# A change to a kernel

A Trainium2 kernel in raw Bass for eight cores. Each change is traced through the code before it is run; then its result is given, and at the end why.

## The inputs

The reference program's inputs, by name, type and shape, before any split over the cores:

~~~text
L0_attn_x: float32 [8, 2048, 1024]
L0_attn_Wq: float32 [1024, 1024]
L0_attn_Wk: float32 [1024, 1024]
L0_attn_Wv: float32 [1024, 1024]
L0_attn_Wo: float32 [1024, 1024]
L0_attn_Wd: float32 [1, 1024]
L0_attn_bd: float32 [1]
L0_attn_out_scale: float32 [1]
L0_ffn_kernel: float32 [1024, 1024]
L0_ffn_bias: float32 [1024]
L0_ffn_a: float32 [1024, 16]
L0_ffn_b: float32 [16, 1024]
L1_attn_W_write: float32 [1024, 1024]
L1_attn_W_read: float32 [1024, 1024]
L1_attn_decay: float32 []
L1_attn_log_alpha: float32 []
L1_ffn_W1: float32 [4096, 1024]
L1_ffn_b1: float32 [4096]
L1_ffn_W2: float32 [1024, 4096]
L1_ffn_b2: float32 [1024]
~~~

## The kernel

This version passes the check below. Parts that the changes do not touch are left out, as marked.

~~~python
import numpy as np
import ml_dtypes
import concourse.bass as bass
import concourse.mybir as mybir
from concourse.bass_utils import run_bass_kernel_spmd
F32 = mybir.dt.float32
BF16 = mybir.dt.bfloat16
FP8 = mybir.dt.float8e4
AF = mybir.ActivationFunctionType
ALU = mybir.AluOpType
AX = mybir.AxisListType
D = 1024
# ... lines 13 to 16 left out
NCH = 16
DFF = 4096
# ... lines 19 to 27 left out
S_RX, S_CT, S_B1, S_IN = 0, 16, 80, 112
S_N = 128
class Waits:
    def __init__(self, eng):
        self.eng, self.had = eng, {}
    def wait_ge(self, sem, value):
        if value > self.had.get(sem.name, 0):
            self.had[sem.name] = value
            self.eng.wait_ge(sem, value)
SCORE0 = [(j, i) for j in range(NT) for i in range(4 * j, NCH)]
SCORE1 = [(j, i) for j in range(NT) for i in range(4 * j + 4)]
S0_AT = {g: n + 1 for n, g in enumerate(SCORE0)}
S1_AT = {g: n + 1 for n, g in enumerate(SCORE1)}
MASK_TRI = {n: 1 + sum(i - 4 * j < 4 for j, i in SCORE0[:n]) for n, (j, i) in enumerate(SCORE0) if i - 4 * j < 4}
PASSES = [(0, 0, 7), (0, 1, 8), (1, 1, 7), (1, 0, 7)]
def ffn1_steps():
    out = []
    for n in range(7):
        out += [("p1", n)] + ([("r12", n - 1), ("p7", n - 1)] if n else []) + [("side", 2 * n), ("p5", n), ("p2", n)]
        out += ([("p4", n - 1)] if n else []) + [("side", 2 * n + 1), ("p6", n), ("p3", n)]
# ... lines 48 to 53 stand in the diff
    m = k = p = r = 0
    for e, (_, _, how) in enumerate(PASSES):
        if how == 8:
            for f in range(16):
                for th in range(2):
                    m, r = m + 1, r + 1
                    F1_AT[e, f, th], RELU_AT[e, f, th] = m, r
        else:
            for step, n in F1_STEPS:
                if step[0] == "p":
                    m += 1
                    F1_AT[e, step, n] = m
                if step in ("p1", "p5", "p6"):
                    k += 1
                    KEEP_AT[e, {"p1": 0, "p5": 2, "p6": 1}[step], n] = k
                if step in ("p7", "p2", "p3"):
                    p += 1
                    PLUS_AT[e, {"p7": 2, "p2": 0, "p3": 1}[step], n] = p
                if step in ("r12", "p7", "p2", "p4"):
                    r += 1
                    RELU_AT[(e,) + {"r12": (n, 1), "p7": (n + 8, 1), "p2": (n, 0), "p4": (n + 8, 0)}[step]] = r
# ... lines 75 to 98 left out
def build_nc():
# ... lines 100 to 109 left out
    kern = din("kern", [D, D])
    b0_in = din("b0", [1, D])
    aT_in = din("aT", [16, D])
    bm_in = din("bm", [16, D])
# ... lines 114 to 117 left out
    b2_in = din("b2", [1, D])
    small_in = din("small", [128, S_N])
    tabF = din("tabF", [128, 2048])
    negT = din("negT", [128, 1024], BF16)
# ... lines 122 to 131 left out
    def sb(name, shape, dt):
        return held_until_end(nc.sbuf_tensor(name, shape, dt))
    def sem(name):
        return held_until_end(nc.semaphore(name))
    def sems(name, n):
        return [sem(f"{name}{k}") for k in range(n)]
    XN = sb("XN", [128, NC8 * CH], BF16)
    V = sb("V", [128, NCH * 1024], BF16)
    R = [sb(f"R{k}", [128, 8192], BF16) for k in range(6)]
    P = sb("P", [128, NCH * 512], BF16)
    XR = sb("XR", [128, 4096], F32)
    ident = sb("identS", [128, 128], BF16)
    MC = sb("MC", [128, 1024], F32)
    MS, CV = MC[:, 0:512], MC[:, 512:1024]
    b2r = sb("b2r", [128, 1024], F32)
    xnat = sb("xnat", [128, 2048], BF16)
    small = sb("smallS", [128, S_N], F32)
    col = sb("col", [128, 208], F32)
    A8 = sb("A8", [128, 1024], FP8)
    pb = [held_until_end(nc.psum_tensor(f"pb{k}", [128, 512], F32)) for k in range(8)]
    pbB = [b.ap().bitcast(BF16) for b in pb]
    Rf = [r.ap().bitcast(F32) for r in R]
    R8 = [r.ap().bitcast(FP8) for r in R]
    PF = P.ap().bitcast(F32)
# ... lines 156 to 161 left out
    c_eps, c_eld, c_mh = cols(), cols(), cols()
    st = [cols(12) for _ in range(2)]
# ... lines 164 to 167 left out
    nm = [cols() for _ in range(3)]
    logit = cols(16)
    ldt = cols(16)
    ld = cols(16)
    wsum = small[:, S_CT:S_CT + 64]
    wmx = cols(5)
    wmr = cols()
    r0, s0 = cols(), cols()
# ... lines 176 to 178 left out
    eg, gam, lg, alp = cols(), cols(), cols(), cols()
    rx = cols(16)
    osc = small[:, S_IN + 1:S_IN + 2]
    ldb_c = [cols(16), logit, ldt]
# ... lines 183 to 191 left out
    def rows(w, k, n=1):
        if n == 1:
            return bass.AP(w.tensor, k * 128 * D, [[D, 128], [1, D]])
        return bass.AP(w.tensor, k * 128 * D, [[D, 128], [128 * D, n], [1, D]])
    def spread(w):
        return bass.AP(w.tensor, 0, [[0, 128], [1, D]])
    def wsq(r, k, a, n):
        return r[:, k * 1024 + a:k * 1024 + a + n]
    xr = [XR[:, 1024 * k:1024 * k + 1024] for k in range(4)]
    xna = [xnat[:, 0:1024], xnat[:, 1024:2048]]
    wdr = PF[:, 0:1024]
    wdj = P[:, 6144:7168]
    Wvo, Wf, G = R[2], R[2], R[5]
    Wp = XR.ap().bitcast(BF16)
    kqf = [Rf[3][:, 0:2048], Rf[3][:, 2048:4096], Rf[4][:, 0:2048], Rf[4][:, 2048:4096]]
    aTs = xnat[0:16, 0:1024]
    bms = xnat[0:16, 1024:2048]
    ngm = A8.ap().bitcast(BF16)
    mask = [Rf[0][:, 512 * k:512 * k + 512] for k in range(3)]
    Bc = Rf[0][:, 1536:2048]
    DT = Rf[0][:, 2048:2560]
    b0r = Rf[0][:, 2560:3584]
    NG = R[0][:, 7168:7680]
    g_sb = R[1][:, 0:4096]
    slot4 = [Rf[3][:, 1024 * k:1024 * k + 1024] for k in range(4)]
# ... lines 217 to 222 stand in the diff
        return P[:, i * 512 + a:i * 512 + a + n]
    stage = st_slot + [MC[:, :], b2r[:, :], slot4[4], slot4[5], Rf[2][:, 3072:4096]]
    w1k = R8[5].rearrange("p (q k c) -> p q k c", q=4, k=4)
    w2k = R8[0].rearrange("p (h k c) -> p h k c", h=2, k=4)
    def unit_place(u):
        n, blk = u % 16, u // 32
        k, i = divmod(n, 4)
        if u // 16 % 2 == 0:
            h, dc = i // 2, k + 4 * (i % 2)
            src = bass.AP(W1T.tensor, 128 * dc * DFF + 2048 * blk + 1024 * h, [[DFF, 128], [1, 1024]])
            return src, R8[5][:, 8192 * h + 1024 * dc:8192 * h + 1024 * dc + 1024]
        f = 2 * k + i % 2 + 8 * (i // 2)
        return rows(W2T, 16 * blk + f), R8[0][:, 1024 * f:1024 * f + 1024]
    def w1_piece(name, k):
        at = {"A11": 0, "A12": 1, "A21": 2, "S3": 2, "A22": 3}
        if name in at:
            return w1k[:, at[name], k, :]
        a = 4096 * {"S1": 0, "S2": 1, "S4": 2}[name] + 1024 * k
        return R8[2][:, a:a + 1024]
    def w2_piece(name, k):
        at = {"B11": (0, 0), "B12": (0, 512), "T3": (0, 512), "B21": (1, 0), "B22": (1, 512)}
        if name in at:
# ... lines 245 to 255 left out
    b1h = small[:, S_B1:S_B1 + NF]
    yrow = [slot4[c % 8] for c in range(NCH)]
# ... lines 258 to 265 left out
    d_small, d_ident, d_wd, d_b2, d_tab1, d_lora = (sem(f"d_{k}") for k in ("small", "ident", "wd", "b2", "tab1", "lora"))
    d_wvo = sems("d_wvo", 8)
    d_x = sems("d_x", 4)
    d_wp, d_qk = sems("d_wp", 2), sems("d_qk", 2)
    d_kn = sems("d_kn", 4)
    d_tab0, d_b0, d_bn, d_thr = sem("d_tab0"), sem("d_b0"), sem("d_bn"), sem("d_thr")
    d_st = sems("d_st", 4)
    d_turn = sems("d_turn", 2)
    d_res = sems("d_res", 6)
    d_ys = sems("d_ys", 6)
    d_unit = sems("d_unit", 9)
    d_yl = sems("d_yl", 8)
# ... lines 278 to 291 stand in the diff
    p_max, p_b0, p_b2, p_thr = (sem(f"p_{k}") for k in ("max", "b0", "b2", "thr"))
    def sum_done(w, blk, name, k):
# ... lines 294 to 299 stand in the diff
        return sum_done("w1", PASSES[e][1], name, k)
    def w2_ready(e, name, k):
        if e == 3:
            return d_get[3 if name in ("T1", "T2", "T4") else 2], 64
        return sum_done("w2", PASSES[e][1], name, k)
    def turned(c):
# ... lines 306 to 308 left out
    bank = {}
    def tensor(t):
# ... lines 311 to 313 left out
        def take(name, sem, value):
            b = ring[0] % 8
            ring[0] += 1
            if held[b]:
                w.wait_ge(*held[b])
            held[b] = (sem, value)
            bank[name] = b
            return b
        def turn(c):
            b = take(("turn", c), a_land, c + 1)
            o = xna[c % 2]
            w.wait_ge(v_nm, c + 1)
# ... lines 326 to 328 left out
            i.then_inc(m_turn, 1)
        for dc in range(8):
            take(("wvo", dc, 0), a_wvo, dc + 1)
        for k in range(8):
            w.wait_ge(d_wvo[k], 32)
            for dc in range(8):
                i = t.matmul(pb[dc][:, :], wsq(R[0], k, dc * 128, 128), wsq(R[1], k, 0, 512),
                             start=(k == 0), stop=(k == 7))
                if k == 7:
                    i.then_inc(m_wvo, 1)
        for dc in range(8):
            b = take(("wvo", dc, 1), a_wvo, 9 + dc)
            for k in range(8):
                i = t.matmul(pb[b][:, :], wsq(R[0], k, dc * 128, 128), wsq(R[1], k, 512, 512),
                             start=(k == 0), stop=(k == 7))
            i.then_inc(m_wvo, 1)
            if dc == 5:
                turn(0)
        turn(1)
        for c in range(NCH):
            if c + 2 < NCH:
                turn(c + 2)
            for hf in range(2):
                b = take(("v0", c, hf), a_v0, 2 * c + hf + 1)
                w.wait_ge(a_land, c + 1)
                for dc in range(8):
                    w.wait_ge(a_wvo, dc + 1 + 8 * hf)
# ... lines 356 to 383 stand in the diff
        gproj(0)
        for j in range(NT):
            for i_ in range(4 * j, NCH):
# ... lines 387 to 396 stand in the diff
                    for hf in range(2):
                        b = take(("lora", dc, hf), v_wf, 2 * dc + hf + 1)
                        w.wait_ge(d_lora, 32)
                        t.matmul(pb[b][:, :], aTs[:, dc * 128:(dc + 1) * 128], bms[:, hf * 512:hf * 512 + 512],
                                 start=True, stop=True).then_inc(m_lora, 1)
            for m in range(4):
                c = 4 * j + m
                bs = [take(("o0", c, hf), v_o0, 2 * c + hf + 1) for hf in range(2)]
                for hf in range(2):
                    for d in range(8):
                        w.wait_ge(v_wf, 2 * d + hf + 1)
                        t.matmul(pb[bs[hf]][:, :], xn(d, 128 * c, 128), wsq(Wf, d, hf * 512, 512),
                                 start=(d == 0), stop=False)
                    for i_ in range(c, NCH):
                        w.wait_ge(v_p0, S0_AT[j, i_])
                        w.wait_ge(a_v0, 2 * i_ + hf + 1)
                        i = t.matmul(pb[bs[hf]][:, :], pt(i_, 128 * m, 128), vc(i_, hf),
                                     start=False, stop=(i_ == NCH - 1))
                    i.then_inc(m_o0, 1)
            if j + 1 < NT:
                gproj(j + 1)
            for c in range(4 * j, 4 * j + 4):
                for hf in range(2):
# ... lines 420 to 426 stand in the diff
            for i_ in range(4 * j + 4):
                k = i_ - 4 * j
                off = 128 * k if k > 0 else 0
                b = take(("s1", j, i_), v_p1, S1_AT[j, i_])
                w.wait_ge(v_pad, 8)
                for ec in range(8):
                    i = t.matmul(pb[b][:, 0:TS - off], xkey(ec, i_), xn(ec, TS * j + off, TS - off),
                                 start=(ec == 0), stop=(ec == 7))
                i.then_inc(m_s1, 1)
            for m in range(4):
                c = 4 * j + m
                for hf in range(2):
                    b = take(("pv", c, hf), v_pv, 2 * c + hf + 1)
                    for i_ in range(c + 1):
                        w.wait_ge(v_p1, S1_AT[j, i_])
                        w.wait_ge(a_v1, 2 * i_ + hf + 1)
                        i = t.matmul(pb[b][:, :], pt(i_, 128 * m, 128), vc(i_, hf), start=(i_ == 0), stop=(i_ == c))
                    i.then_inc(m_pv, 1)
        def f1_product(e, b, name, n, rhs, first, last):
            for k in range(4):
                w.wait_ge(*w1_ready(e, name, k))
                i = t.matmul(pb[b][:, :], w1_piece(name, k)[:, 128 * n:128 * n + 128], rhs[:, k, :],
                             start=(first and k == 0), stop=(k == 3), skip_group_check=not (first and last))
            i.then_inc(m_f1, 1)
        def f1_seven(e, p):
            X, Y, Z = {}, {}, {}
# ... lines 453 to 478 left out
        def f1_eight(e, p):
            for f in range(16):
                for th in range(2):
                    b = take(("f1", e, f, th), a_relu, RELU_AT[e, f, th])
                    for dc in range(8):
                        w.wait_ge(*w1_ready(e, "A11", dc % 4))
# ... lines 485 to 488 left out
        def f2(e):
            at = 28 * e
            where = {}
            for u, k in F2_STEPS:
                first, last = k in F2_OPENS, k in F2_ENDS
# ... lines 494 to 497 left out
                else:
                    before = {"Y3": "Y5", "X6": "X1", "X7": "X6", "X4": "X7"}[k]
                    w.wait_ge(v_y, at + F2_AT[u, before])
                b = where[u, x]
                hn, wn = F2_WHAT[k]
                for f in range(8):
                    if hn:
                        w.wait_ge(v_hs, 16 * e + HS_AT[u, hn])
                        lhs = hs[hn][:, 128 * f:128 * f + 128]
                    else:
                        th, kh = {"X1": (0, 0), "Z2": (0, 1), "X4": (1, 1)}[k]
                        w.wait_ge(*h_ready(e, 8 * kh + f, u // 2))
                        lhs = Hv[:, 8 * kh + f, 256 * u + 128 * th:256 * u + 128 * th + 128]
# ... lines 511 to 520 left out
    def vector(v):
        w = Waits(v)
        def ln_stats(n, buf):
            a, b = n % 2, n % 3
            w.wait_ge(v_ag, n - 1)
            v.bn_stats(st[a][:, 0:6], buf[:, 0:512]).then_inc(v_st, 1)
        def ln_stats2(n, buf):
            a, b = n % 2, n % 3
            v.bn_stats(st[a][:, 6:12], buf[:, 512:1024]).then_inc(v_st, 1)
            w.wait_ge(v_st, 2 * n + 2)
            v.bn_aggr(mv[b], st[a]).then_inc(v_ag, 1)
        def ln_norm(n, buf):
            b = n % 3
            w.wait_ge(a_ln, 2 * n + 2)
            v.tensor_scalar(xna[n % 2], buf, mv[b][:, 0:1], rs[b], ALU.subtract, ALU.mult).then_inc(v_nm, 1)
# ... lines 536 to 539 left out
        def ln0_b(c):
            w.wait_ge(m_turn, c - 1)
            w.wait_ge(v_lgt, c - 1)
            ln_norm(c, xr[c % 4])
            w.wait_ge(d_wd, 16)
            w.wait_ge(v_nm, c + 1)
            w.wait_ge(v_lgt, c)
            v.scalar_tensor_tensor(wdj, xna[c % 2], 1.0, wdr, ALU.mult, ALU.mult,
                                   accum_out=logit[:, c:c + 1]).then_inc(v_lgt, 1)
        v.memset(c_eps, EPS_LN)
# ... lines 550 to 555 stand in the diff
        for c in range(3):
            ln0_a(c + 1)
            ln0_b(c)
        for c in range(NCH):
            if c + 4 < NCH:
# ... lines 561 to 594 stand in the diff
            j, i = SCORE0[n]
            k = i - 4 * j
            m, wd, u0 = n % 3, 128 * (k + 1), 384 - 128 * k
            w.wait_ge(d_tab0, 32)
            w.wait_ge(v_p0, n - 2)
            v.scalar_tensor_tensor(mask[m][:, 0:wd], DT[:, u0:u0 + wd], ld[:, i:i + 1], NG[:, u0:u0 + wd],
# ... lines 601 to 609 stand in the diff
            while begun[0] - ended[0] > lag:
                u = ended[0]
                ended[0] += 1
                w.wait_ge(a_unit, u + 1)
                for a in after:
                    w.wait_ge(*a)
                v.tensor_scalar(unit_place(u)[1], stage[UNIT_SLOT[u]], 2.0 * QUN, QUN, ALU.min, ALU.subtract,
# ... lines 617 to 622 left out
        def weight_sums(g, n, *after):
            rule, piece = (W1_RULE, w1_piece) if g[0] == "w1" else (W2_RULE, w2_piece)
            while n and todo[g] and SUM_UNIT[g] + 4 * todo[g][0][1] + 3 < ended[0]:
# ... lines 626 to 632 left out
                v.tensor_tensor(piece(name, k), piece(x, k), piece(y, k), ALU.add if op == "+" else ALU.subtract,
                                saturate=False).then_inc(v_sum[g], 1)
                n -= 1
        def x_sum(p, n, *after):
# ... lines 637 to 642 left out
            v.tensor_tensor(Xs[:, n - 1], x, y, ALU.subtract).then_inc(v_xs, 1)
        for j in range(NT):
            for i in range(4 * j, NCH):
                n, k = S0_AT[j, i] - 1, i - 4 * j
                wd = 128 * (k + 1) if k < 4 else 512
                mask_tri(n + 2)
                w.wait_ge(m_s0, n + 1)
# ... lines 650 to 655 stand in the diff
                        w.wait_ge(m_lora, 2 * dc + hf + 1)
                        w.wait_ge(v_kq, 2 * (dc // 2) + 2)
                        w.wait_ge(m_v0, 32)
                        v.tensor_tensor(wsq(Wf, dc, hf * 512, 512), pb[bank["lora", dc, hf]][:, :],
                                        kqf[dc // 2][:, (dc % 2) * 1024 + hf * 512:(dc % 2) * 1024 + hf * 512 + 512],
                                        ALU.add).then_inc(v_wf, 1)
            for m in range(4):
                c = 4 * j + m
                n, buf = NCH + c, rbuf[c]
                for hf in range(2):
# ... lines 666 to 668 left out
                    v.tensor_tensor(o, pb[bank["o0", c, hf]][:, :], o, ALU.add).then_inc(v_o0, 1)
# ... lines 670 to 673 left out
                w.wait_ge(a_ln, 2 * n + 2)
                v.tensor_scalar_add(r1[n % 3], rs[n % 3], 1.0).then_inc(v_ad, 1)
                v.tensor_scalar(nm[n % 3], mv[n % 3][:, 0:1], rs[n % 3], -1.0, ALU.mult, ALU.mult).then_inc(v_ad, 1)
                if c < 2:
                    w.wait_ge(m_lora, 16)
# ... lines 679 to 681 left out
                if c == 9:
                    w.wait_ge(a_stat, 64)
                    v.reduce_sum(gs[:, 0:1], wsum[:, 0:32], axis=AX.X)
                    v.reduce_sum(gs[:, 1:2], wsum[:, 32:64], axis=AX.X).then_inc(v_thr, 1)
            if j == 2:
                w.wait_ge(p_thr, 2)
                v.reciprocal(rq, gsr).then_inc(v_thr, 1)
                w.wait_ge(v_thr, 2)
                v.tensor_scalar(rq, rq, QUN, None, ALU.mult).then_inc(v_thr, 1)
# ... lines 691 to 696 left out
            for i in range(4 * j + 4):
# ... lines 698 to 700 left out
                if k >= 0:
                    w.wait_ge(a_tab, 1)
                    wd = TS - 128 * k
                    v.tensor_tensor(pt(i, 128 * k, wd), pb[b][:, 0:wd], MC[:, 0:wd], ALU.mult).then_inc(v_p1, 1)
                else:
                    w.wait_ge(a_dec, 4)
                    w.wait_ge(a_tab, 2)
                    v.scalar_tensor_tensor(pt(i, 0, 512), pb[b][:, :], rx[:, -k - 1:-k], CV, ALU.mult,
                                           ALU.mult).then_inc(v_p1, 1)
# ... lines 710 to 715 left out
            for m in range(4):
                c = 4 * j + m
                for hf in range(2):
# ... lines 719 to 721 left out
                    v.tensor_tensor(o, pb[bank["pv", c, hf]][:, :], o, ALU.add).then_inc(v_pv, 1)
# ... lines 723 to 735 left out
        w.wait_ge(d_small, 16)
        v.tensor_scalar(b1h, b1h, 1.0 / QUN, None, ALU.mult).then_inc(v_b1, 1)
        def f1_plus(e, step, n):
            x, i = {"p7": ("x", 2), "p2": ("z", 0), "p3": ("y", 1)}[step]
            w.wait_ge(m_f1, F1_AT[e, step, n])
            w.wait_ge(a_keep, KEEP_AT[e, i, n])
            o = tmp[n % 2][i]
            v.tensor_tensor(o, pb[bank["f1" + x, e, n]][:, :], o, ALU.add).then_inc(v_plus, 1)
        def h_sum(e, u, name):
# ... lines 745 to 755 left out
            if name == "S2" and u:
                w.wait_ge(v_hs, 16 * e + HS_AT[u - 1, "S4"])
            v.tensor_tensor(hv[name], x, y, op).then_inc(v_hs, 1)
        def f2(e, side):
            p, at = PASSES[e][0], 28 * e
# ... lines 761 to 763 left out
            for s, (u, k) in enumerate(F2_STEPS):
                row, hf = F2_GOES[k]
                c = 8 * p + 2 * u + row
                w.wait_ge(m_f2, at + s + 1)
# ... lines 768 to 771 left out
                else:
                    w.wait_ge(v_y, at)
                y = yrow[c][:, 512 * hf:512 * hf + 512]
                v.tensor_tensor(y, pb[bank["f2", e, u, k[0]]][:, :], y, ALU.add).then_inc(v_y, 1)
# ... lines 776 to 788 left out
        def side(s):
            if s < 24 and s % 3 < 2:
                unit_step(1, 48, read1, (d_put[0], 64))
            if s == 24:
                unit_end(0, read1, (d_put[0], 64))
# ... lines 794 to 810 left out
    def scalar(s):
        w = Waits(s)
        s.dma_start(small[:, :], small_in).then_inc(d_small, 16)
        s.dma_start(ident[:, :], ident_in).then_inc(d_ident, 16)
        def read_bank(o, name, done, scale=None):
            b = pb[bank[name]][:, :]
            i = s.copy(o, b) if scale is None else s.activation(o, b, AF.Copy, scale=scale)
            i.then_inc(done, 1)
        def ln_scale(n):
            b = n % 3
            w.wait_ge(v_ag, n + 1)
            w.wait_ge(v_cst, 1)
            s.activation(lnv[b], mv[b][:, 1:2], AF.Ln, bias=c_eps).then_inc(a_ln, 1)
            w.wait_ge(a_ln, 2 * n + 1)
            s.activation(rs[b], lnv[b], AF.Exp, scale=-0.5).then_inc(a_ln, 1)
        def land(c):
            w.wait_ge(m_turn, c + 1)
# ... lines 828 to 833 stand in the diff
        for dc in range(8):
            w.wait_ge(m_wvo, 9 + dc)
            read_bank(wsq(Wvo, dc, 512, 512), ("wvo", dc, 1), a_wvo, osc)
            if dc in (1, 2, 3):
                ln_scale(dc - 1)
            if dc == 5:
                land(0)
            if dc == 6:
                ln_scale(3)
        land(1)
        for c in range(NCH):
            if c + 4 < NCH:
                ln_scale(c + 4)
            if c + 2 < NCH:
                land(c + 2)
# ... lines 849 to 874 stand in the diff
            j, i = SCORE0[n]
            m = n % 3
            if n in MASK_TRI:
                wd = 128 * (i - 4 * j + 1)
                w.wait_ge(v_mask, MASK_TRI[n])
                s.activation(mask[m][:, 0:wd], mask[m][:, 0:wd], AF.Exp).then_inc(a_mask, 1)
            else:
                w.wait_ge(v_dec, 6 + j)
                w.wait_ge(d_tab0, 32)
# ... lines 884 to 901 stand in the diff
                u = stat_n[0]
                if u == 64:
                    return
                stat_n[0] += 1
                k = u % 4
                w.wait_ge(d_st[k], 16 * (u // 4 + 1))
                w.wait_ge(v_dec, 8)
                s.activation(st_slot[k], st_slot[k], AF.Abs, accum_out=wsum[:, u:u + 1]).then_inc(a_stat, 1)
        def unit_begin(n, hi):
            for _ in range(n):
# ... lines 912 to 916 left out
                w.wait_ge(d_unit[UNIT_SLOT[u]], 16 * UNIT_FILL[u])
                w.wait_ge(v_thr, 3)
                s.activation(buf, buf, AF.Relu, bias=c_q,
                             scale=rq[:, u // 16 % 2:u // 16 % 2 + 1]).then_inc(a_unit, 1)
        for j in range(NT):
            for i in range(4 * j, NCH):
# ... lines 923 to 928 stand in the diff
                ln_scale(n)
                w.wait_ge(v_nm, n + 1)
                w.wait_ge(v_ad, 2 * c + 2)
                s.activation(buf, buf, AF.Identity, bias=nm[n % 3], scale=r1[n % 3]).then_inc(a_tr, 1)
                stat(3)
            if j + 1 < NT:
                gproj(j + 1, lambda ec: stat() if ec % 2 else None)
            for m in range(4):
                c = 4 * j + m
                for hf in range(2):
                    w.wait_ge(m_v1, 2 * c + hf + 1)
                    read_bank(vc(c, hf), ("v1", c, hf), a_v1)
# ... lines 941 to 954 left out
        def keep(e, step, n):
            x, i = {"p1": ("x", 0), "p5": ("y", 2), "p6": ("x", 1)}[step]
            w.wait_ge(m_f1, F1_AT[e, step, n])
# ... lines 958 to 960 left out
            elif e:
                last = max(d for d in range(e) if PASSES[d][2] == 7)
                before = {0: (n + 6, 0), 1: (n + 6, 1), 2: (n + 14, 1)}[i]
                w.wait_ge(a_relu, RELU_AT[(last,) + before])
            s.copy(tmp[n % 2][i], pb[bank["f1" + x, e, n]][:, :]).then_inc(a_keep, 1)
        def relu(e, f, th, src):
            b = PASSES[e][1]
            w.wait_ge(v_b1, 1)
            s.activation(Hv[:, f, 512 * th:512 * th + 512], src, AF.Relu, scale=QUN ** -2,
                         bias=b1h[:, 16 * b + f:16 * b + f + 1]).then_inc(a_relu, 1)
        def f1_seven(e):
            for step, n in F1_STEPS:
# ... lines 973 to 983 left out
                if step == "p4":
                    w.wait_ge(m_f1, F1_AT[e, "p4", n])
# ... lines 986 to 990 left out
        for f in range(16):
            for th in range(2):
                w.wait_ge(m_f1, F1_AT[1, f, th])
                relu(1, f, th, pb[bank["f1", 1, f, th]][:, :])
# ... lines 995 to 998 left out
    def gpsimd(g):
        w = Waits(g)
        for k in range(8):
            g.dma_start(wsq(R[0], k, 0, 1024), rows(Wv, k)).then_inc(d_wvo[k], 16)
            g.dma_start(wsq(R[1], k, 0, 1024), rows(WoT, k)).then_inc(d_wvo[k], 16)
        w.wait_ge(d_x[3], 16)
        for k in range(2):
            g.dma_start(R[3][:, k * 4096:(k + 1) * 4096], rows(Ww, 4 * k, 4)).then_inc(d_wp[k], 16)
            g.dma_start(R[4][:, k * 4096:(k + 1) * 4096], rows(WrT, 4 * k, 4)).then_inc(d_wp[k], 16)
        w.wait_ge(m_wvo, 16)
# ... lines 1009 to 1026 stand in the diff
            else:
                w.wait_ge(d_ys[c % 6], 16 * (c // 6))
            g.dma_start(rbuf[c], rows(x_in, c)).then_inc(d_res[c % 6], 16)
        def resid_bias(c):
            w.wait_ge(d_res[c % 6], 16 * (c // 6 + 1))
            w.wait_ge(d_b0, 16)
# ... lines 1033 to 1037 left out
        for j in range(NT):
            for m in range(4):
                c = 4 * j + m
                w.wait_ge(a_tr, c + 1)
                w.wait_ge(d_b2, 16)
                g.tensor_add(rbuf[c], rbuf[c], b2r[:, :]).then_inc(p_b2, 1)
# ... lines 1044 to 1052 left out
                if c == 9:
                    w.wait_ge(v_thr, 1)
                    g.tensor_reduce(gsr[0:1, :], gs, axis=AX.C, op=ALU.add).then_inc(p_thr, 1)
            if j == 2:
                w.wait_ge(d_thr, 32)
                g.tensor_scalar(gsr, gsr, 1.0 / (DFF * D), EPS_BN, ALU.mult, ALU.add).then_inc(p_thr, 1)
            for m in range(4):
                c = 4 * j + m
                w.wait_ge(v_pv, 2 * c + 2)
                g.dma_start(rows(res_d, c), rbuf[c]).then_inc(d_ys[c % 6], 16)
                if m in (1, 2) and j < 3:
                    resid_load(c + 5)
        for n, (name, k) in enumerate(SUMS["w2", 0]):
# ... lines 1066 to 1069 left out
            g.tensor_tensor(w2_piece(name, k), w2_piece(x, k), w2_piece(y, k),
                            ALU.add if op == "+" else ALU.subtract, saturate=False).then_inc(v_sum["w2", 0], 1)
    def sync(s):
        w = Waits(s)
        def x_load(c):
            s.dma_start(xr[c % 4], rows(x_in, c)).then_inc(d_x[c % 4], 16)
        w.wait_ge(d_wvo[6], 32)
        for c in range(4):
            x_load(c)
        s.dma_start(wdr, spread(Wd)).then_inc(d_wd, 16)
# ... lines 1080 to 1096 stand in the diff
                u = stat_n[0]
                if u == 64:
                    return
                stat_n[0] += 1
                if u < 4:
                    w.wait_ge(v_wf, 16)
# ... lines 1103 to 1105 left out
                src = rows(W2T, u - 32)
                if u < 32:
                    src = bass.AP(W1T.tensor, 128 * dc * DFF + q * 1024, [[DFF, 128], [1, 1024]])
                s.dma_start(st_slot[u % 4], src).then_inc(d_st[u % 4], 16)
        def unit_load(n):
            for _ in range(n):
# ... lines 1112 to 1120 left out
                elif k == 5:
                    w.wait_ge(p_b2, NCH)
                elif k == 8:
                    w.wait_ge(m_o0, 2 * NCH)
# ... lines 1125 to 1128 left out
        for j in range(NT):
            if j > 0:
                stat_load((NCH - 4 * j) // 2)
            for m in range(4):
                c = 4 * j + m
                w.wait_ge(v_nm, NCH + c + 1)
# ... lines 1135 to 1148 left out
        def res_load(c):
# ... lines 1150 to 1156 left out
            s.dma_start(yrow[c], rows(res_d, c)).then_inc(d_yl[c % 8], 16)
        def stash_store(i, k):
            o, src = stash_ap(i, k)
            g = (("w1", 0), ("w2", 0))[i // 2]
            w.wait_ge(v_sum[g], 16)
            s.dma_start(o, src).then_inc(d_put[i], 16)
        def stash_load(i):
            w.wait_ge(d_put[i], 64)
            for k in range(4):
                src, o = stash_ap(i, k)
                s.dma_start(o, src).then_inc(d_get[i], 16)
# ... lines 1168 to 1183 left out
        def f2_stores(e, side):
            n = {}
            for s_n, (u, k) in enumerate(F2_STEPS):
                at = (u,) + F2_GOES[k]
# ... lines 1188 to 1191 left out
        def side(s_n):
            if s_n in (7, 13, 20):
                c = 8 + 2 * (7, 13, 20).index(s_n)
                res_load(c)
                res_load(c + 1)
# ... lines 1197 to 1217 left out
def _tables():
# ... lines 1219 to 1221 left out
    tab = np.empty((128, 2048), dtype=f)
# ... lines 1223 to 1229 left out
    small = np.zeros((128, S_N), dtype=f)
# ... lines 1231 to 1236 left out
def kernel(L0_attn_x, L0_attn_Wq, L0_attn_Wk, L0_attn_Wv, L0_attn_Wo,
# ... lines 1238 to 1245 left out
    tab, neg, small = _tables()
# ... lines 1247 to 1279 left out
~~~

## The check

Each version is built for the chip and then run in the instruction-level simulator with its race detector on. The run must end, and the outputs must be finite and agree with the reference within bounds. A version can fail by a data race, a semaphore race, a deadlock, NaN or inf, wrong values, a read of memory that it has not written, or a refusal by the build. The simulator fills memory that was never written with NaN and refuses most reads of bytes that still belong to an earlier tile. The race detector takes semaphore waits and drains, with what follows from them, as order. Queue order serves between TensorE's matmuls and transposes, except in the row-tile case below; on another engine it does not order a compute instruction's write after an earlier compute instruction's read, whatever the distance. It also counts as data races, when nothing orders them, two engines on one PSUM bank and 32-partition quadrant, reads included; two matmuls from different row tiles of one tiling mode into one bank and quadrant; and two Pool instructions in which different Q7 cores both read or both write the same 16 partitions, the cores being counted from each operand's start partition. A wait on an engine's compute instruction covers its earlier compute instructions. Most reads of SBUF or PSUM bytes last written under another tensor's name are refused, padding included.

## Change 1, to the kernel above

~~~diff
--- before.py
+++ after.py
@@ -48,6 +48,17 @@
     out += [("p1", 7), ("r12", 6), ("p7", 6), ("side", 14), ("p5", 7), ("p6", 7), ("p4", 6), ("side", 15)]
     return out + [("p2", 7), ("p7", 7), ("side", 16), ("p3", 7), ("r12", 7), ("side", 17), ("p4", 7)]
 F1_STEPS = ffn1_steps()
+W7_STEPS = [g for g in F1_STEPS if g[0] in ("p1", "p2", "p3", "p4", "p5", "p6", "p7")]
+W7_AT = {g: k + 1 for k, g in enumerate(W7_STEPS)}
+W7_ACT = {g: k + 1 for k, g in enumerate(g for g in W7_STEPS if g[0] in ("p1", "p5", "p6", "p4"))}
+W7_DVE = {g: k + 1 for k, g in enumerate(g for g in W7_STEPS if g[0] in ("p7", "p2", "p3"))}
+GP_ORDER = (4, 5, 6, 7, 0, 1, 2, 3)
+GP_AT = {ec: n + 1 for n, ec in enumerate(GP_ORDER)}
+W7_SUMS = ("T1", "S1", "S2", "T2", "S4", "T3", "S3", "T4")
+W7_WHAT = {"p1": ("A11", "B11"), "p2": ("A12", "B21"), "p3": ("S4", "B22"), "p4": ("A22", "T4"),
+           "p5": ("S1", "T1"), "p6": ("S2", "T2"), "p7": ("S3", "T3")}
+W7_RULE = {"S1": ("A21", "+", "A22"), "S2": ("S1", "-", "A11"), "S3": ("A11", "-", "A21"), "S4": ("A12", "-", "S2"),
+           "T1": ("B12", "-", "B11"), "T2": ("B22", "-", "T1"), "T3": ("B22", "-", "B12"), "T4": ("B21", "-", "T2")}
 F1_AT, KEEP_AT, PLUS_AT, RELU_AT = {}, {}, {}, {}
 F1_END = {}
 def count_ffn1():
@@ -217,6 +228,30 @@
     slot4 += [Rf[4][:, 1024 * k:1024 * k + 1024] for k in range(4)]
     rbuf = [slot4[c % 6] for c in range(NCH)]
     st_slot = [slot4[6], slot4[7], Rf[1][:, 2048:3072], Rf[1][:, 3072:4096]]
+    def halves(r):
+        return r.rearrange("p (h k c) -> p h k c", h=2, k=4)
+    def quad(r):
+        return r.rearrange("p (k c) -> p k c", k=4)
+    w7_sum = {(0, "S1"): R[5][:, 0:2048], (0, "S2"): R[5][:, 2048:4096], (0, "S4"): R[5][:, 4096:6144],
+              (0, "T1"): P[:, 0:2048], (0, "T2"): P[:, 2048:4096], (0, "T4"): P[:, 4096:6144],
+              (1, "S1"): R[2][:, 0:2048], (1, "S2"): R[2][:, 2048:4096], (1, "S4"): R[2][:, 4096:6144],
+              (1, "T1"): b2r.ap().bitcast(BF16), (1, "T2"): MC.ap().bitcast(BF16), (1, "T4"): xnat[:, :]}
+    def w7_blk(g, name):
+        at = {"A11": (0, 0), "A21": (0, 512), "A12": (1, 0), "A22": (1, 512), "S3": (0, 512), "T3": (0, 512)}
+        if name[0] in "AB" or name in at:
+            src = R[3 * (1 - g)] if name[0] in "AS" else R[3 * (1 - g) + 1]
+            h, c = at.get(name) or {"B11": (0, 0), "B12": (0, 512), "B21": (1, 0), "B22": (1, 512)}[name]
+            return halves(src.ap())[:, h, :, c:c + 512]
+        return quad(w7_sum[g, name])
+    w7_tmp = [[PF[:, 3072:3584], PF[:, 3584:4096], Rf[2][:, 3072:3584]],
+              [Rf[2][:, 3584:4096], Rf[5][:, 3072:3584], Rf[5][:, 3584:4096]],
+              [Rf[2][:, 3584:4096], PF[:, 0:512], PF[:, 512:1024]]]
+    def w7_kept(step, n):
+        i = {"p1": 0, "p2": 0, "p6": 1, "p3": 1, "p5": 2, "p7": 2}[step]
+        return w7_tmp[0 if n % 2 == 0 else 1 if n < 4 else 2][i]
+    def w7_out(step, n):
+        m, hf = {"p2": (0, 0), "p3": (0, 512), "p4": (4, 0), "p7": (4, 512)}[step]
+        return wsq(G if n >= 4 else Wp, n % 4 + m, hf, 512)
     def vc(c, hf):
         return V[:, c * 1024 + hf * 512:c * 1024 + hf * 512 + 512]
     def pt(i, a, n):
@@ -278,14 +313,15 @@
     d_out = sems("d_out", 8)
     d_put = sems("d_put", 4)
     d_get = sems("d_get", 4)
-    m_wvo, m_turn, m_v0, m_wp, m_g, m_lora, m_gp = (sem(f"m_{k}") for k in ("wvo", "turn", "v0", "wp", "g", "lora", "gp"))
+    m_wvo, m_turn, m_v0, m_w7, m_lora, m_gp = (sem(f"m_{k}") for k in ("wvo", "turn", "v0", "w7", "lora", "gp"))
     m_s0, m_o0, m_v1, m_s1, m_pv, m_f1, m_f2 = (sem(f"m_{k}") for k in ("s0", "o0", "v1", "s1", "pv", "f1", "f2"))
-    a_wvo, a_ln, a_land, a_v0, a_dec, a_wp, a_g, a_gp = (
-        sem(f"a_{k}") for k in ("wvo", "ln", "land", "v0", "dec", "wp", "g", "gp"))
+    a_wvo, a_ln, a_land, a_v0, a_dec, a_w7, a_gp = (
+        sem(f"a_{k}") for k in ("wvo", "ln", "land", "v0", "dec", "w7", "gp"))
     a_mask, a_tab, a_tr, a_stat, a_v1, a_unit, a_keep, a_relu = (
         sem(f"a_{k}") for k in ("mask", "tab", "tr", "stat", "v1", "unit", "keep", "relu"))
-    v_cst, v_pad, v_st, v_ag, v_nm, v_lgt, v_dec, v_kq0, v_kq, v_mask, v_tab, v_p0, v_wf = (
-        sem(f"v_{k}") for k in ("cst", "pad", "st", "ag", "nm", "lgt", "dec", "kq0", "kq", "mask", "tab", "p0", "wf"))
+    v_cst, v_pad, v_st, v_ag, v_nm, v_lgt, v_dec, v_ws, v_w7, v_kq0, v_kq, v_mask, v_tab, v_p0, v_wf = (
+        sem(f"v_{k}") for k in ("cst", "pad", "st", "ag", "nm", "lgt", "dec", "ws", "w7", "kq0", "kq", "mask", "tab",
+                                "p0", "wf"))
     v_o0, v_ad, v_p1, v_pv, v_thr, v_unit, v_xs, v_b1, v_plus, v_hs, v_y = (
         sem(f"v_{k}") for k in ("o0", "ad", "p1", "pv", "thr", "unit", "xs", "b1", "plus", "hs", "y"))
     v_sum = {("w1", 0): sem("v_w1s0"), ("w2", 0): sem("p_w2s0"), ("w1", 1): sem("v_w1s1"), ("w2", 1): sem("v_w2s1")}
@@ -294,6 +330,14 @@
         if (name, k) in SUMS[w, blk]:
             return v_sum[w, blk], SUMS[w, blk].index((name, k)) + 1
         return v_unit, SUM_UNIT[w, blk] + 4 * k + 4
+    def w7_ready(g, name):
+        if name[0] in "ST":
+            return v_ws, 8 * g + W7_SUMS.index(name) + 1
+        return (d_qk if g else d_wp)[int(name in ("A12", "A22", "B21", "B22"))], 32
+    def w7_done(g, dc, hf):
+        n = 4 * g + dc % 4
+        step = {(0, 0): "p2", (0, 1): "p3", (1, 0): "p4", (1, 1): "p7"}[dc // 4, hf]
+        return (a_w7, W7_ACT["p4", n]) if step == "p4" else (v_w7, W7_DVE[step, n])
     def w1_ready(e, name, k):
         if e == 3:
             return d_get[1 if name in ("S1", "S2", "S4") else 0], 64
@@ -356,28 +400,36 @@
                     i = t.matmul(pb[b][:, :], xn(dc, 128 * c, 128), wsq(Wvo, dc, hf * 512, 512),
                                  start=(dc == 0), stop=(dc == 7))
                 i.then_inc(m_v0, 1)
-        for dc in range(8):
-            for hf in range(2):
-                b = take(("wp", dc, hf), a_wp, 2 * dc + hf + 1)
-                for k in range(8):
-                    w.wait_ge(d_wp[k // 4], 32)
-                    i = t.matmul(pb[b][:, :], wsq(R[3], k, dc * 128, 128), wsq(R[4], k, hf * 512, 512),
-                                 start=(k == 0), stop=(k == 7))
-                i.then_inc(m_wp, 1)
-        for dc in range(8):
-            for hf in range(2):
-                b = take(("g", dc, hf), a_g, 2 * dc + hf + 1)
-                for k in range(8):
-                    w.wait_ge(d_qk[k // 4], 32)
-                    i = t.matmul(pb[b][:, :], wsq(R[0], k, dc * 128, 128), wsq(R[1], k, hf * 512, 512),
-                                 start=(k == 0), stop=(k == 7))
-                i.then_inc(m_g, 1)
+        X, Y, Z = {}, {}, {}
+        for step, n in W7_STEPS:
+            if step == "p1":
+                X[n] = take(("w7x", n), a_w7, W7_ACT["p4", n])
+                Y[n] = take(("w7y", n), v_w7, W7_DVE["p3", n])
+                Z[n] = take(("w7z", n), v_w7, W7_DVE["p2", n])
+            b = Z[n] if step == "p2" else Y[n] if step in ("p5", "p3") else X[n]
+            if step == "p6":
+                w.wait_ge(a_w7, W7_ACT["p1", n])
+            if step == "p7":
+                w.wait_ge(a_w7, W7_ACT["p6", n])
+            if step == "p4":
+                w.wait_ge(v_w7, W7_DVE["p7", n])
+            if step == "p3":
+                w.wait_ge(a_w7, W7_ACT["p5", n])
+            first, last = step in ("p1", "p5", "p2"), step in ("p4", "p3", "p2")
+            a_name, b_name = W7_WHAT[step]
+            w.wait_ge(*w7_ready(n // 4, a_name))
+            w.wait_ge(*w7_ready(n // 4, b_name))
+            lhs, rhs = w7_blk(n // 4, a_name), w7_blk(n // 4, b_name)
+            for k in range(4):
+                i = t.matmul(pb[b][:, :], lhs[:, k, 128 * (n % 4):128 * (n % 4) + 128], rhs[:, k, :],
+                             start=(first and k == 0), stop=(k == 3), skip_group_check=not (first and last))
+            i.then_inc(m_w7, 1)
         def gproj(j):
-            for ec in range(8):
-                b = take(("gp", j, ec), a_gp, 8 * j + ec + 1)
+            for n, ec in enumerate(GP_ORDER):
+                b = take(("gp", j, ec), a_gp, 8 * j + n + 1)
                 w.wait_ge(a_land, 4 * j + 4)
-                for dc in range(8):
-                    w.wait_ge(a_g, 2 * dc + ec // 4 + 1)
+                for dc in (0, 1, 2, 4, 5, 6, 3, 7):
+                    w.wait_ge(*w7_done(1, dc, ec // 4))
                     i = t.matmul(pb[b][:, :], wsq(G, dc, ec * 128, 128), xn(dc, TS * j, TS),
                                  start=(dc == 0), stop=(dc == 7))
                 i.then_inc(m_gp, 1)
@@ -387,10 +439,10 @@
                 k = i_ - 4 * j
                 n = 128 * (k + 1) if k < 4 else 512
                 b = take(("s0", j, i_), v_p0, S0_AT[j, i_])
-                for ec in range(8):
-                    w.wait_ge(a_gp, 8 * j + ec + 1)
+                for ec in GP_ORDER:
+                    w.wait_ge(a_gp, 8 * j + GP_AT[ec])
                     i = t.matmul(pb[b][:, 0:n], xn(ec, 128 * i_, 128), g_sb[:, ec * 512:ec * 512 + n],
-                                 start=(ec == 0), stop=(ec == 7))
+                                 start=(ec == GP_ORDER[0]), stop=(ec == GP_ORDER[7]))
                 i.then_inc(m_s0, 1)
                 if j == 0 and 6 <= k < 14:
                     dc = k - 6
@@ -420,7 +472,7 @@
                     b = take(("v1", c, hf), a_v1, 2 * c + hf + 1)
                     w.wait_ge(*turned(c))
                     for dc in range(8):
-                        w.wait_ge(a_wp, 2 * dc + hf + 1)
+                        w.wait_ge(*w7_done(0, dc, hf))
                         i = t.matmul(pb[b][:, :], xn(dc, 128 * c, 128), wsq(Wp, dc, hf * 512, 512),
                                      start=(dc == 0), stop=(dc == 7))
                     i.then_inc(m_v1, 1)
@@ -550,6 +602,10 @@
         v.memset(c_eld, EPS_LD)
         v.memset(c_q, QUN)
         v.memset(c_mh, -0.5).then_inc(v_cst, 1)
+        w.wait_ge(a_dec, 1)
+        v.tensor_scalar_add(gam, eg, 1.0).then_inc(v_dec, 1)
+        w.wait_ge(v_dec, 1)
+        v.reciprocal(gam, gam).then_inc(v_dec, 1)
         for dc in range(NC8):
             v.memset(XN[:, dc * CH:dc * CH + PAD], 0.0).then_inc(v_pad, 1)
         ln0_a(0)
@@ -561,34 +617,66 @@
                 ln0_a(c + 4)
             if c + 3 < NCH:
                 ln0_b(c + 3)
-        w.wait_ge(a_dec, 1)
-        v.tensor_scalar_add(gam, eg, 1.0).then_inc(v_dec, 1)
-        w.wait_ge(v_dec, 1)
-        v.reciprocal(gam, gam).then_inc(v_dec, 1)
-        w.wait_ge(v_lgt, NCH)
-        v.tensor_scalar(ldt, logit, small[:, S_IN:S_IN + 1], None, ALU.add).then_inc(v_dec, 1)
-        w.wait_ge(a_dec, 5)
-        v.tensor_scalar_add(ldt, ldt, 1.0).then_inc(v_dec, 1)
-        w.wait_ge(v_dec, 4)
-        v.reciprocal(ldt, ldt).then_inc(v_dec, 1)
-        w.wait_ge(a_dec, 6)
-        w.wait_ge(d_small, 16)
-        for j in range(3):
-            v.tensor_tensor(ldb_c[j], ld, small[:, S_CT + 16 * j:S_CT + 16 * j + 16], ALU.mult).then_inc(v_dec, 1)
-        for k in range(4):
+        def w7_sum_made(g, name):
+            x, op, y = W7_RULE[name]
+            if g == 1:
+                w.wait_ge(m_v0, 32)
+                w.wait_ge(m_turn, NCH)
+            w.wait_ge(*w7_ready(g, x))
+            w.wait_ge(*w7_ready(g, y))
+            v.tensor_tensor(w7_blk(g, name), w7_blk(g, x), w7_blk(g, y),
+                            ALU.add if op == "+" else ALU.subtract).then_inc(v_ws, 1)
+        def w7_plus(step, n):
+            w.wait_ge(m_w7, W7_AT[step, n])
+            w.wait_ge(a_w7, W7_ACT[{"p2": "p1", "p3": "p6", "p7": "p5"}[step], n])
+            w.wait_ge(a_dec, 2)
+            x = {"p2": "z", "p3": "y", "p7": "x"}[step]
+            v.scalar_tensor_tensor(w7_out(step, n), pb[bank["w7" + x, n]][:, :], 1.0 / 32.0 if n >= 4 else alp,
+                                   w7_kept(step, n), ALU.mult, ALU.add).then_inc(v_w7, 1)
+        def kern_max(k):
             w.wait_ge(d_kn[k], 16)
             v.reduce_max(wmx[:, k:k + 1], kqf[k], axis=AX.X, apply_absolute_value=True).then_inc(v_kq0, 1)
-        w.wait_ge(v_kq0, 4)
-        v.reduce_max(wmx[:, 4:5], wmx[:, 0:4], axis=AX.X).then_inc(v_kq0, 1)
-        w.wait_ge(d_bn, 32)
-        v.tensor_scalar_mul(s0, wmr, 1.0 / 7.0).then_inc(v_kq0, 1)
-        w.wait_ge(v_kq0, 6)
-        v.reciprocal(r0, s0).then_inc(v_kq0, 1)
-        w.wait_ge(v_kq0, 7)
-        for k in range(4):
+        def kern_step(k):
+            w.wait_ge(d_bn, 32)
+            w.wait_ge(v_kq0, 7)
             v.tensor_scalar(kqf[k], kqf[k], r0, MAGIC, ALU.mult, ALU.add).then_inc(v_kq, 1)
             w.wait_ge(v_kq, 2 * k + 1)
             v.tensor_scalar(kqf[k], kqf[k], -MAGIC, s0, ALU.add, ALU.mult).then_inc(v_kq, 1)
+        w.wait_ge(v_lgt, NCH)
+        for name in W7_SUMS:
+            w7_sum_made(0, name)
+        for step, n in W7_STEPS:
+            if step in ("p7", "p2", "p3"):
+                w7_plus(step, n)
+            if (step, n) == ("p3", 0):
+                w.wait_ge(v_lgt, NCH)
+                v.tensor_scalar(ldt, logit, small[:, S_IN:S_IN + 1], None, ALU.add).then_inc(v_dec, 1)
+                w7_sum_made(1, "T1")
+            if (step, n) == ("p3", 1):
+                w.wait_ge(a_dec, 5)
+                v.tensor_scalar_add(ldt, ldt, 1.0).then_inc(v_dec, 1)
+                w.wait_ge(v_dec, 4)
+                v.reciprocal(ldt, ldt).then_inc(v_dec, 1)
+            if (step, n) == ("p7", 1):
+                w7_sum_made(1, "S1")
+                w7_sum_made(1, "S2")
+            if (step, n) == ("p3", 2):
+                w.wait_ge(a_dec, 6)
+                w.wait_ge(d_small, 16)
+                for j in range(3):
+                    v.tensor_tensor(ldb_c[j], ld, small[:, S_CT + 16 * j:S_CT + 16 * j + 16],
+                                    ALU.mult).then_inc(v_dec, 1)
+                w7_sum_made(1, "T2")
+            if (step, n) == ("p7", 2):
+                w7_sum_made(1, "S4")
+                w7_sum_made(1, "T3")
+            if (step, n) == ("p3", 3):
+                w7_sum_made(1, "S3")
+                w7_sum_made(1, "T4")
+            if (step, n) in (("p2", 6), ("p3", 6), ("p7", 6), ("p7", 7)):
+                kern_max({("p2", 6): 0, ("p3", 6): 1, ("p7", 6): 2, ("p7", 7): 3}[step, n])
+        w.wait_ge(v_kq0, 4)
+        v.reduce_max(wmx[:, 4:5], wmx[:, 0:4], axis=AX.X).then_inc(v_kq0, 1)
         def mask_tri(n):
             if n not in MASK_TRI:
                 return
@@ -601,9 +689,12 @@
                                    ALU.mult, ALU.add).then_inc(v_mask, 1)
         mask_tri(0)
         mask_tri(1)
-        w.wait_ge(a_dec, 3)
-        w.wait_ge(d_tab1, 48)
-        v.scalar_tensor_tensor(MS, MS, lg, ngm, ALU.mult, ALU.add).then_inc(v_tab, 1)
+        w.wait_ge(d_bn, 32)
+        v.tensor_scalar_mul(s0, wmr, 1.0 / 7.0).then_inc(v_kq0, 1)
+        w.wait_ge(v_kq0, 6)
+        v.reciprocal(r0, s0).then_inc(v_kq0, 1)
+        kern_step(0)
+        kern_step(1)
         begun, ended = [0], [0]
         todo = {g: list(s) for g, s in SUMS.items()}
         def unit_end(lag, *after):
@@ -650,6 +741,12 @@
                 w.wait_ge(a_mask, n + 1)
                 v.tensor_tensor(pt(i, 0, wd), pb[bank["s0", j, i]][:, 0:wd], mask[n % 3][:, 0:wd],
                                 ALU.mult).then_inc(v_p0, 1)
+                if j == 0 and i in (2, 4):
+                    kern_step(1 + i // 2)
+                if j == 0 and i == 15:
+                    w.wait_ge(a_dec, 3)
+                    w.wait_ge(d_tab1, 48)
+                    v.scalar_tensor_tensor(MS, MS, lg, ngm, ALU.mult, ALU.add).then_inc(v_tab, 1)
                 if j == 0 and 6 <= k < 14:
                     dc = k - 6
                     for hf in range(2):
@@ -828,6 +925,12 @@
             w.wait_ge(v_pad, 8)
             s.copy(xn_cols(c), pbB[bank["turn", c]].rearrange("p (a c) -> p a c", a=NC8)).then_inc(a_land, 1)
         w.wait_ge(d_small, 16)
+        s.activation(eg, small[:, S_IN + 2:S_IN + 3], AF.Exp, scale=-1.0).then_inc(a_dec, 1)
+        s.activation(alp, small[:, S_IN + 3:S_IN + 4], AF.Exp).then_inc(a_dec, 1)
+        w.wait_ge(v_dec, 2)
+        s.activation(lg, gam, AF.Ln).then_inc(a_dec, 1)
+        w.wait_ge(a_dec, 3)
+        s.activation(rx, small[:, S_RX:S_RX + 16], AF.Exp, scale=lg).then_inc(a_dec, 1)
         for dc in range(8):
             w.wait_ge(m_wvo, dc + 1)
             read_bank(wsq(Wvo, dc, 0, 512), ("wvo", dc, 0), a_wvo, osc)
@@ -849,26 +952,23 @@
             for hf in range(2):
                 w.wait_ge(m_v0, 2 * c + hf + 1)
                 read_bank(vc(c, hf), ("v0", c, hf), a_v0)
-        s.activation(eg, small[:, S_IN + 2:S_IN + 3], AF.Exp, scale=-1.0).then_inc(a_dec, 1)
-        s.activation(alp, small[:, S_IN + 3:S_IN + 4], AF.Exp).then_inc(a_dec, 1)
-        w.wait_ge(v_dec, 2)
-        s.activation(lg, gam, AF.Ln).then_inc(a_dec, 1)
-        w.wait_ge(a_dec, 3)
-        s.activation(rx, small[:, S_RX:S_RX + 16], AF.Exp, scale=lg).then_inc(a_dec, 1)
-        w.wait_ge(v_dec, 3)
-        s.activation(ldt, ldt, AF.Exp, scale=-1.0).then_inc(a_dec, 1)
-        w.wait_ge(v_dec, 5)
-        s.activation(ld, ldt, AF.Ln, bias=c_eld).then_inc(a_dec, 1)
-        for dc in range(8):
-            for hf in range(2):
-                w.wait_ge(m_wp, 2 * dc + hf + 1)
-                w.wait_ge(a_dec, 2)
-                w.wait_ge(v_nm, NCH)
-                read_bank(wsq(Wp, dc, hf * 512, 512), ("wp", dc, hf), a_wp, alp)
-        for dc in range(8):
-            for hf in range(2):
-                w.wait_ge(m_g, 2 * dc + hf + 1)
-                read_bank(wsq(G, dc, hf * 512, 512), ("g", dc, hf), a_g, 1.0 / 32.0)
+        w.wait_ge(a_dec, 2)
+        w.wait_ge(v_nm, NCH)
+        w.wait_ge(v_lgt, NCH)
+        for step, n in W7_STEPS:
+            if step in ("p1", "p5", "p6", "p4"):
+                w.wait_ge(m_w7, W7_AT[step, n])
+                b = pb[bank["w7y" if step == "p5" else "w7x", n]][:, :]
+                if step != "p4" and n >= 2:
+                    w.wait_ge(v_w7, W7_DVE[{"p1": "p2", "p6": "p3", "p5": "p7"}[step], n - 2])
+                s.activation(w7_out(step, n) if step == "p4" else w7_kept(step, n), b, AF.Copy,
+                             scale=1.0 / 32.0 if n >= 4 else alp).then_inc(a_w7, 1)
+            if (step, n) == ("p1", 1):
+                w.wait_ge(v_dec, 3)
+                s.activation(ldt, ldt, AF.Exp, scale=-1.0).then_inc(a_dec, 1)
+            if (step, n) == ("p1", 2):
+                w.wait_ge(v_dec, 5)
+                s.activation(ld, ldt, AF.Ln, bias=c_eld).then_inc(a_dec, 1)
         def mask_exp(n):
             if n >= len(SCORE0):
                 return
@@ -884,18 +984,13 @@
                 w.wait_ge(v_p0, n - 2)
                 s.activation(mask[m], Bc, AF.Exp, bias=ldb_c[j][:, i:i + 1], scale=ld[:, i:i + 1]).then_inc(a_mask, 1)
         def gproj(j, side):
-            for ec in range(8):
-                w.wait_ge(m_gp, 8 * j + ec + 1)
-                w.wait_ge(m_g, 16)
+            for n, ec in enumerate(GP_ORDER):
+                w.wait_ge(m_gp, 8 * j + n + 1)
                 read_bank(g_sb[:, ec * 512:(ec + 1) * 512], ("gp", j, ec), a_gp)
-                side(ec)
+                side(n)
         mask_exp(0)
         mask_exp(1)
         gproj(0, lambda ec: None)
-        w.wait_ge(v_tab, 1)
-        s.activation(MS, MS, AF.Exp).then_inc(a_tab, 1)
-        w.wait_ge(d_tab1, 48)
-        s.activation(CV, CV, AF.Exp, scale=lg).then_inc(a_tab, 1)
         stat_n, begun = [0], [0]
         def stat(n=1):
             for _ in range(n):
@@ -923,6 +1018,11 @@
                 mask_exp(S0_AT[j, i] + 1)
                 if j > 0 and (i - 4 * j) % 2 == 1:
                     stat()
+            if j == 0:
+                w.wait_ge(v_tab, 1)
+                s.activation(MS, MS, AF.Exp).then_inc(a_tab, 1)
+                w.wait_ge(d_tab1, 48)
+                s.activation(CV, CV, AF.Exp, scale=lg).then_inc(a_tab, 1)
             for m in range(4):
                 c = 4 * j + m
                 n, buf = NCH + c, rbuf[c]
@@ -1009,18 +1109,15 @@
         for k in range(2):
             g.dma_start(R[0][:, k * 4096:(k + 1) * 4096], rows(Wq, 4 * k, 4)).then_inc(d_qk[k], 16)
             g.dma_start(R[1][:, k * 4096:(k + 1) * 4096], rows(Wk, 4 * k, 4)).then_inc(d_qk[k], 16)
-        w.wait_ge(m_turn, 15)
-        w.wait_ge(v_lgt, 15)
-        g.dma_start(aTs, aT_in).then_inc(d_lora, 16)
-        w.wait_ge(m_turn, 16)
-        w.wait_ge(v_lgt, 16)
-        g.dma_start(bms, bm_in).then_inc(d_lora, 16)
         w.wait_ge(v_kq0, 5)
         g.tensor_reduce(wmr[0:1, :], wmx[:, 4:5], axis=AX.C, op=ALU.max).then_inc(p_max, 1)
         w.wait_ge(p_max, 1)
         g.dma_start(bnc[0:1, 0:1], wmr[0:1, :]).then_inc(d_bn, 16)
         w.wait_ge(d_bn, 16)
         g.dma_start(wmr, bass.AP(bnc.tensor, 0, [[0, 128], [1, 1]])).then_inc(d_bn, 16)
+        w.wait_ge(m_w7, len(W7_STEPS))
+        g.dma_start(aTs, aT_in).then_inc(d_lora, 16)
+        g.dma_start(bms, bm_in).then_inc(d_lora, 16)
         def resid_load(c):
             if c < 6:
                 w.wait_ge(v_wf, 16)
@@ -1080,17 +1177,17 @@
         for c in range(4, NCH):
             w.wait_ge(v_nm, c - 3)
             x_load(c)
-        s.dma_start(b2r[:, :], spread(b2_in)).then_inc(d_b2, 16)
+        s.dma_start(ngm, negT[:, 512:1024]).then_inc(d_tab1, 16)
+        for k in range(4):
+            w.wait_ge(m_w7, W7_AT["p4", 3])
+            s.dma_start(kqf[k], rows(kern, 2 * k, 2)).then_inc(d_kn[k], 16)
+        w.wait_ge(m_w7, len(W7_STEPS))
+        s.dma_start(Rf[0][:, 1536:2560], tabF[:, 0:1024]).then_inc(d_tab0, 16)
+        s.dma_start(NG, negT[:, 0:512]).then_inc(d_tab0, 16)
         s.dma_start(MS, tabF[:, 1024:1536]).then_inc(d_tab1, 16)
         s.dma_start(CV, tabF[:, 1536:2048]).then_inc(d_tab1, 16)
-        s.dma_start(ngm, negT[:, 512:1024]).then_inc(d_tab1, 16)
-        w.wait_ge(m_wp, 16)
-        for k in range(4):
-            s.dma_start(kqf[k], rows(kern, 2 * k, 2)).then_inc(d_kn[k], 16)
-        w.wait_ge(m_g, 16)
-        s.dma_start(Rf[0][:, 1536:2560], tabF[:, 0:1024]).then_inc(d_tab0, 16)
-        s.dma_start(NG, negT[:, 0:512]).then_inc(d_tab0, 16)
         s.dma_start(b0r, spread(b0_in)).then_inc(d_b0, 16)
+        s.dma_start(b2r[:, :], spread(b2_in)).then_inc(d_b2, 16)
         stat_n, unit_n = [0], [0]
         def stat_load(n=1):
             for _ in range(n):
~~~

### Trace

1. Hunks in order.
 - Tables: W7_STEPS, its ACT and DVE counts, GP_ORDER, and sum and product names.
 - Buffers: w7_sum in R5, P, R2, b2r, MC, xnat; w7_tmp in P, R2, R5; outputs in Wp (XR) and G (R5).
 - Semaphores: m_wp, m_g, a_wp, a_g go; m_w7, a_w7, v_w7, v_ws come.
 - TensorE: two 1024-cubed products become seven-product steps; gproj and score orders change.
 - VectorE: gam moves first; sums, adds, kern_max and kern_step move; MS moves to i == 15.
 - ScalarE: the decay moves first; Copy steps replace the reads; MS/CV exps move after the first score loop.
 - Pool: lora loads move after m_w7. Sync: kern, tables, b0 and b2 move.

2. Step order. From `ffn1_steps` the filtered list starts p1 0, p5 0, p2 0, p6 0, p3 0, p1 1, p7 0, p5 1, p2 1, p4 0, p6 1, p3 1. It ends p1 7, p7 6, p5 7, p6 7, p4 6, p2 7, p7 7, p3 7, p4 7. That is 7 × 8 = 56 entries, the value sync and Pool wait for.

3. Is the algebra right? X holds P1, then P1+P6, then +P7, then +A22·T4. Y holds P5, then +S4·B22. Outputs: C11 = P2 + kept P1; C12 = Y + kept (P1+P6); C22 = X after p7 + kept P5; C21 = X after p4, with T4 = B21−T2. Signs agree. `w7_out` gives rows n%4 or n%4+4, halves 0 or 512, and `w7_done` inverts it. Kept values and PSUM carry the same scale, alp or 1/32.

4. Blocks. `halves` gives column h·4096 + k·1024 + c. A is the stationary, already transposed operand, so A21 = (K half 0, M half 1) = (0, 512) is right, and A12 is (1, 0). B12 is (0, 512). Half-1 names wait on d_wp[1] or d_qk[1] at 32, the full count of both DMAs.

5. In-place S3 and T3 overwrite A21 and B12. Does queue order alone separate them from the reads in S1 and T1? S2 takes x = S1 and waits v_ws ≥ 2 (group 1: ≥ 10), before T3 and S3 are issued; this covers both T1 and S1. No product reads A21 or B12. The creation order matches W7_SUMS: 9 T1, 10 S1, 11 S2, 12 T2, 13 S4, 14 T3, 15 S3, 16 T4.

6. PSUM banks. Before W7 the ring has advanced 16+16+32 = 64, so n takes (0,1,2), (3,4,5), (6,7,0), (1,2,3), … up to (5,6,7). Z[2] takes X[0]'s bank, waiting for a_w7 of p4 0, which precedes p1 2. Z[7] takes bank 7, X[5]'s; p4 5 precedes p1 7. Within a bank, p6 waits for the p1 copy, p7 for the p6 copy, p4 for the DVE p7, and p3 for the p5 copy. The Trainium skill says two engines on one bank and quadrant at once collide; these waits leave one engine at a time. Each opening product has start at k == 0, and continuations accumulate with the bits set.

7. Kept buffers. tmp[0] is P 6144:8192 (bf16) plus R2 6144:7168. `wdj` lies in the former; ScalarE waits v_lgt NCH. R2 was Wvo; m_w7 follows the v0 matmuls on TensorE. For n = 2 the copies wait on v_w7 of n−2 for p2, p3, p7. n = 5 moves to tmp[2], whose PF 0:1024 holds group 0's T1; p5 3 has finished by then.

8. R5 overlap: tmp[1] columns 6144:8192 against G rows 6 and 7. ScalarE's p5 5 waits v_w7 of p7 3, the last reader of tmp[1]'s R5 part. ScalarE's p4 6 comes later. VectorE's p7 6 waits m_w7 p7 6, TensorE's p7 6 waits a_w7 p6 6, so that VectorE write is ordered after its own old read too. G rows 0–5 cover group 0's S1, S2, S4, all consumed by n ≤ 3 before p2 4.

9. Wp over XR: VectorE waits v_lgt NCH before the sums, covering its LN reads; ScalarE waits v_nm NCH and v_lgt NCH. T1 over wdr is covered by the same v_lgt wait.

10. Group 1 sums need R2, b2r, MC, xnat free: `w.wait_ge(m_v0, 32)` and `w.wait_ge(m_turn, NCH)` come first. The b2, MS, CV and lora loads now wait for m_w7 = 56, so they do not overwrite T1, T2 or T4 early. ngm is in A8, untouched.

11. kern loads overwrite R3/R4 after m_w7 of p4 3. That step follows p3 3 and p7 3 and waits v_ws 8, so both TensorE and VectorE are done with group 0. kern_max runs from p2 6 onward, behind d_kn. Then v_kq0 counts 4, 5, s0 6, r0 7; kern_step k = 0, 1 early, 2 at i = 2, 3 at i = 4, ahead of the lora add at i = 6 that asks for v_kq.

12. Decay cycle? ScalarE does eg, alp, then waits v_dec 2; VectorE waits a_dec 1 and then makes 1 and 2. Neither needs more. Later ScalarE waits v_dec 3 after p1 1; VectorE makes it after p3 0, which needs only p6 0 from ScalarE. v_dec 5 after p1 2 needs p3 1, which needs p6 1 from ScalarE, and a_dec 5; p6 1 and a_dec 5 are both earlier on ScalarE. ldb_c then waits a_dec 6 before writing over ldt and logit. Counts 6, 7, 8 agree with `6 + j`.

13. Is a sum made too late for TensorE? p5 4 needs S1 (after p7 1); p6 4 needs T2 (after p3 2); p3 4 needs S4 (after p7 2); p7 4 and p4 4 need S3 and T4 (after p3 3). All the triggers precede those products, so no cycle.

14. gproj: dc order starts at 0 and ends at 7, matching start and stop; ec order 4–7 first, with release count n+1 and score wait GP_AT. ScalarE uses the same order. g_sb over R1 is written after m_gp, hence after all W7 matmuls. Its waits cover p2, p3, p4 and p7 of n = 4–7, so m_s0 and m_lora also order later P and Wf writes after kept reads.

15. Tables: mask_tri waits d_tab0, issued after 56. MS multiplies at i == 15 after d_tab1 48; ScalarE waits v_tab after its j = 0 mask loop, before s1 needs a_tab. Pool's max needs v_kq0 5 only, so no loop with d_bn.

16. Legality: adds have one PSUM input; ScalarE Copy with alp as scale was already used by `read_bank`; sums are [128,4,512] bf16. Semaphore total is unchanged and no SBUF tensor is added.

17. Weighing: no race or cycle was found. The residual doubt is bf16 rounding of the S and T sums, which adds error to Wp and G against bounds that are not printed. The riskiest access is G rows 6 and 7 over tmp[1], closed by ScalarE's wait on v_w7 of `n - 2`. The forecast is a pass.

Verdict before the run: it passes the check (chance of passing: 78 in 100).

### Result

The version passed the check. It also gave the right result on a Trainium2 chip.

## Why change 1 passed

A near version failed with a data race:

~~~text
RaceCondition: Single-core race (core 0)
WRITE(P) without proper synchronization with prior op READ(P) which is DVE instruction #94, but this WRITE is only synchronized with DVE instructions through #93.
Prior Instruction I-5483 : DVE TensorScalarPtr out=[dt.bfloat16@P_set+6144:[[8192, 128], [1, 1024]], dt.float32@col_set+60:[[208, 128], [1, 1]]] in=[dt.bfloat16@xnat_set+1024:[[2048, 128], [1, 1024]], 1, dt.float32@P_set:[[4096, 128], [1, 1024]]] op0=AluOpType.mult reverse0=False op1=AluOpType.mult reverse1=False apply_transpose=False is_tensor_scalar_addr=False is_scalar_tensor_tensor=True is_tensor_tensor_scan=False negate_second_output=False  update:S[v_lgt]++1
[cut]
~~~

From that version to this one:

~~~diff
--- before.py
+++ after.py
@@ -643,4 +643,5 @@
             w.wait_ge(v_kq, 2 * k + 1)
             v.tensor_scalar(kqf[k], kqf[k], -MAGIC, s0, ALU.add, ALU.mult).then_inc(v_kq, 1)
+        w.wait_ge(v_lgt, NCH)
         for name in W7_SUMS:
             w7_sum_made(0, name)
~~~

The riskiest spot is the first group of sums on VectorE. `w7_sum` puts group 0's T1 at `P[:, 0:2048]`, which are the bytes of `wdr = PF[:, 0:1024]`. The last reader of `wdr` is the `scalar_tensor_tensor` in `ln0_b(15)`, also on VectorE, which ends in `.then_inc(v_lgt, 1)`.

Both instructions sit on one engine, but the check does not let queue order put a write after an earlier read. Of `v_lgt`, `ln0_b(15)` itself waits only for 15 (its wait for `v_nm` 16 covers the `ln_norm` before the read, not the read), and `w7_sum_made(0, "T1")` waits only for its DMA. The line that orders the pair is `w.wait_ge(v_lgt, NCH)` just before `for name in W7_SUMS:`.

The near version lacked exactly that line. Its message names a READ(P) by a DVE TensorScalarPtr with input `P_set:[[4096, 128], [1, 1024]]` as float32 and update `S[v_lgt]++1`, which is the `wdr` read. The odd half of `xnat` and the accumulator at `col_set+60` fit a late odd c. The write is synchronized only through DVE #93, the read is #94. The writing instruction is cut off; by the printed code it is the group 0 T1 sum, the first sum and the only VectorE write to the bytes of `wdr` before that engine's next `v_lgt` wait. ScalarE's own `v_lgt` wait does not cover a VectorE write.

The deciding rule comes from the check's description and the message.

The trace in hindsight. Step 9 decided it: "T1 over wdr is covered by the same v_lgt wait", the VectorE wait before the sums, which is the single line added since the near version. Step 7 holds too: for `wdj` it cites ScalarE's wait, which is right because the new writes into that buffer are ScalarE copies. Step 11's counts, and its order ahead of the lora add at i = 6, also hold. The result settles step 17's doubt about bf16 rounding of the S and T sums, within this check's bounds and on the chip run.

To carry over. When a change puts a new buffer over bytes that the same non-TensorE engine read earlier, look for a semaphore wait that covers that last read (its own increment, a later one of that engine, or a chain through another engine that waited for it) before the first new write; queue order does not supply it, nor does a wait that only another engine makes.
